# A change to a kernel

A Trainium2 kernel in raw Bass. Each change is traced through the code before it is run; then its result is given, and at the end why.

## The inputs

From the reference program:

~~~python
kernel_name = 'mk_decoder_preln_d2_seqx_r8_0cbc77'
~~~

The reference program's inputs, by name, type and shape:

~~~text
x: float32 [16, 128, 256]
ctx_2048: float32 [16, 128, 256]
L0_attn_w_q: float32 [256, 256]
L0_attn_w_k: float32 [256, 256]
L0_attn_w_v: float32 [256, 256]
L0_attn_w_o: float32 [256, 256]
L0_xattn_w: float32 [256]
L0_xattn_u: float32 [256]
L0_ffn_w1: float32 [704, 256]
L0_ffn_w2: float32 [704, 256]
L0_ffn_w3: float32 [256, 704]
L1_attn_Wq: float32 [256, 256]
L1_attn_Wk: float32 [64, 256]
L1_attn_Wv: float32 [64, 256]
L1_attn_Wo: float32 [256, 256]
L1_xattn_Wq: float32 [512, 256]
L1_xattn_Wk: float32 [256, 64]
L1_xattn_Wv: float32 [256, 64]
L1_xattn_Wsk: float32 [256, 64]
L1_xattn_Wsv: float32 [256, 64]
L1_xattn_Wo: float32 [256, 256]
L1_ffn_W_base: float32 [256, 256]
L1_ffn_b_base: float32 [256]
L1_ffn_A_s: float32 [256, 16]
L1_ffn_B_s: float32 [16, 256]
L1_ffn_A_r: float32 [6, 256, 16]
L1_ffn_B_r: float32 [6, 16, 256]
L1_ffn_W_router: float32 [256, 6]
L1_ffn_b_router: float32 [6]
~~~

## The kernel

This version passes the check below. Parts that the changes do not touch are left out, as marked.

~~~python
from contextlib import ExitStack
import numpy as np
import concourse.bass as bass
from concourse import mybir
F32 = mybir.dt.float32
F16 = mybir.dt.float16
BF16 = mybir.dt.bfloat16
ALU = mybir.AluOpType
ACT = mybir.ActivationFunctionType
AX = mybir.AxisListType
P = 128
NB = 16
C = 256
HID = 704
HPAD = 768
NE, RANK = 6, 16
MAGIC = 12582912.0
LN_EPS = 1e-5
BIG = -1e30
QSCALE8 = float(1.0 / np.sqrt(np.float32(8.0)))
def wait(eng, sem, value):
    if isinstance(value, int):
        if value <= 0:
            return
    else:
        assert value.min_val > 0
    eng.wait_ge(sem, value)
def wait_apart(eng, sem, value, net):
    eng.wait_ge(sem, value)
    eng.memset(net.dve_idle[:], 0.0)
class Chain:
    def __init__(self, eng, sem, done):
        self.eng, self.sem, self.done, self.n = eng, sem, done, 0
    def link(self, ins):
        self.n += 1
        ins.then_inc(self.sem, 1)
        self.eng.wait_ge(self.sem, self.done + self.n)
    def link_apart(self, ins, net):
        self.n += 1
        ins.then_inc(self.sem, 1)
        wait_apart(self.eng, self.sem, self.done + self.n, net)
def clear_semaphores(nc, sems):
    ids = sorted(x.num for x in sems)
    firsts = [n for n in ids if n - 1 not in ids]
    lasts = [n for n in ids if n + 1 not in ids]
    for first, last in zip(firsts, lasts):
        nc.gpsimd.sem_clear(range(first, last + 1))
    nc.all_engine_barrier()
class Net:
    pass
def order(text):
    out = []
    for word in text.split():
        shift = 0
        for sign in "+-":
            if sign in word:
                word, steps_away = word.split(sign)
                shift = int(sign + steps_away)
        name, _, arg = word.partition(".")
        out.append((name, int(arg or 0), shift))
    return out
ORDERS = {
# ... lines 63 to 122 left out
def setup_stage(nc, net, dram):
    with ExitStack() as ctx:
        sums = ctx.enter_context(nc.sbuf_tensor("abs_sums", [P, 7], F32))
        mean = ctx.enter_context(nc.sbuf_tensor("abs_means", [P, 7], F32))
        inv = ctx.enter_context(nc.sbuf_tensor("inv_means", [P, 7], F32))
        wa = ctx.enter_context(nc.sbuf_tensor("w_attn_f32", [P, 2, 4 * C], F32))
        w12 = ctx.enter_context(nc.sbuf_tensor("w12_f32", [P, 2, 2, HPAD], F32))
        w3 = ctx.enter_context(nc.sbuf_tensor("w3_f32", [P, 6, C], F32))
        masks = ctx.enter_context(nc.sbuf_tensor("masks_f32", [P, 5, P], F32))
        ps = ctx.enter_context(nc.psum_tensor("ps_sum", [P, 512], F32))
        sems = []
        def sem(name):
            sems.append(ctx.enter_context(nc.semaphore(name)))
            return sems[-1]
        s_x = sem("x_loaded")
        s_const = sem("const_loaded")
        s_wa = sem("w_attn_loaded")
        s_wf = sem("w_ffn_loaded")
        s_zero = sem("pads_zeroed")
        s_sums = sem("sums_ready")
        s_tot = sem("totals_ready")
        s_ch = sem("setup_dve_chain")
        s_rnd = sem("magic_ready")
        s_tern = sem("ternary_ready")
        ctx.callback(clear_semaphores, nc, sems)
        block = ctx.enter_context(nc.Block())
        consts = [(net.ident[:], dram["ident"]), (net.ident16[:], dram["ident16"]),
                  (masks[:], dram["masks"]), (net.ones[:], dram["ones"]),
                  (net.rope_c[:], dram["rope_c"]), (net.rope_s[:], dram["rope_s"]),
                  (net.w_l1a[:], dram["w_l1a"]), (net.wo_l1a[:], dram["wo_l1a"]),
                  (net.w_l1x_c[:], dram["w_l1x_c"]), (net.w_l1x_x[:], dram["w_l1x_x"]), (net.wo_l1x[:], dram["wo_l1x"]),
                  (net.alibi_q[:], dram["alibi_q"]), (net.alibi_k[:], dram["alibi_k"]),
                  (net.wkv_wu[:], dram["wkv_wu"]), (net.w_moe[:], dram["w_moe"]), (net.b_moe[:], dram["b_moe"]),
                  (net.router_b[:], dram["router_b"]), (net.tri6[:], dram["tri6"])]
        @block.sync
        def _(sp):
            sp.dma_start(wa[:], dram["w_l0"]).then_inc(s_wa, 16)
            for q in range(4):
                sp.dma_start(net.X[:, q * 4 * C:(q + 1) * 4 * C].rearrange("p (b c) -> p b c", c=C),
                             dram["x"][4 * q:4 * q + 4].rearrange("b p c -> p b c")).then_inc(s_x, 16)
            sp.wait_ge(s_zero, 3)
            sp.dma_start(w12[:, :, 0, 0:HID], dram["w1"]).then_inc(s_wf, 16)
            sp.dma_start(w12[:, :, 1, 0:HID], dram["w2"]).then_inc(s_wf, 16)
            sp.dma_start(w3[:, 0:5, :], dram["w3"][0:640].rearrange("(t p) n -> p t n", p=P)).then_inc(s_wf, 16)
            sp.dma_start(w3[0:64, 5, :], dram["w3"][640:704]).then_inc(s_wf, 16)
            for dst, src in consts:
                sp.dma_start(dst, src).then_inc(s_const, 16)
            sp.wait_ge(s_x, 4 * 16)
            sp.wait_ge(s_const, 16 * len(consts))
        @block.gpsimd
        def _(pool):
            pool.memset(w12[:, :, 0, HID:HPAD], 0.0).then_inc(s_zero, 1)
            pool.memset(w12[:, :, 1, HID:HPAD], 0.0).then_inc(s_zero, 1)
            pool.memset(w3[:, 5, :], 0.0).then_inc(s_zero, 1)
            pool.memset(net.mhalf[:], -0.5).then_inc(net.s_ready, 1)
        mats = [(wa[:, :, m * C:(m + 1) * C], net.w_l0[:, :, m * C:(m + 1) * C]) for m in range(4)]
        mats += [(w12[:, :, m, :], net.w12[:, :, m, :]) for m in range(2)] + [(w3[:], net.w3[:])]
        @block.vector
        def _(dve):
            ch = Chain(dve, s_ch, 0)
            dve.wait_ge(s_wa, 16)
            for m, (src, _) in enumerate(mats):
                if m == 4:
                    dve.wait_ge(s_zero, 3)
                    dve.wait_ge(s_wf, 4 * 16)
                dve.tensor_reduce(sums[:, m:m + 1], src, AX.XY, ALU.add, apply_absolute_value=True).then_inc(s_sums, 1)
            dve.wait_ge(s_const, 16 * len(consts))
            dve.tensor_copy(net.identb[:], net.ident[:])
            for dst, heads, m in ((net.cmask[:, 0], 4, 0), (net.cmask[:, 1], 4, 1), (net.xmask[:, 1], 4, 4)):
                dve.tensor_copy(dst.rearrange("p (h k) -> p h k", k=P), masks[:, m].unsqueeze(1).to_broadcast([P, heads, P]))
            dve.tensor_copy(net.xmask[:, 2].rearrange("p (h k) -> p h k", k=64), masks[:, 4, 0:64].unsqueeze(1).to_broadcast([P, 8, 64]))
            for m in range(2):
                dve.tensor_copy(net.xmask[:, 0].rearrange("p (j t e k) -> p j t e k", j=2, t=2, e=2)[:, :, :, m, :],
                                masks[:, 2 + m].rearrange("p (t k) -> p t k", t=2).unsqueeze(1).to_broadcast([P, 2, 2, 64]))
            dve.wait_ge(s_tot, 1)
            ch.link(dve.tensor_scalar(mean[:, 0:4], ps[:, 0:4], 1.0 / (C * C), 1e-5, ALU.mult, ALU.max))
            ch.link(dve.tensor_scalar(mean[:, 4:7], ps[:, 4:7], 1.0 / (C * HID), 1e-8, ALU.mult, ALU.add))
            ch.link(dve.tensor_copy(net.gain_l0[:], mean[:, 0:4]))
            ch.link(dve.reciprocal(inv[:], mean[:]))
            for m, (src, _) in enumerate(mats):
                ch.link(dve.tensor_scalar(src, src, inv[:, m:m + 1], 1.0, ALU.mult, ALU.min))
                dve.tensor_scalar(src, src, -1.0, MAGIC, ALU.max, ALU.add).then_inc(s_rnd, 1)
        @block.tensor
        def _(pe):
            pe.wait_ge(s_sums, 7)
            pe.wait_ge(s_const, 16 * len(consts))
            pe.matmul(ps[:, 0:7], net.ones[:], sums[:], start=True, stop=True).then_inc(s_tot, 1)
        @block.scalar
        def _(act):
            for m, (src, dst) in enumerate(mats):
                act.wait_ge(s_rnd, m + 1)
                act.activation(dst, src, ACT.Copy, bias=-MAGIC).then_inc(s_tern, 1)
            act.wait_ge(s_tern, 7)
class Kind:
    def __init__(self, name):
        self.name = name
        self.l0, self.l1a, self.l1x = name == "l0", name == "l1a", name == "l1x"
# ... lines 220 to 230 left out
        self.mrow = 64 if self.l0 else 32
def looped_iterations(eng, run, first, lo, hi, last):
    for it in range(first, lo):
        run(it, it % 2)
    with eng.Fori(lo, hi - 1, 2) as i:
        run(i, 0)
        run(i + 1, 1)
    for it in range(hi, last + 1):
        run(it, it % 2)
def steps(stage, engine, it, par, n):
    for name, arg, shift in ORDERS[stage, engine]:
        b = it + shift
        if isinstance(it, int) and not 0 <= b < n:
            continue
        yield name, arg, b, (par + shift) % 2
def attention_stage(nc, net, dram, kd):
    with ExitStack() as ctx:
        def sb(name, shape, dt=F32):
            return ctx.enter_context(nc.sbuf_tensor(f"{kd.name}_{name}", shape, dt))
        sems = []
        def sem(name):
            sems.append(ctx.enter_context(nc.semaphore(f"{kd.name}_{name}")))
            return sems[-1]
        X, d, NC_, NST, NQB, NKB, NH, NJ = net.X, kd.d, kd.nc, kd.nst, kd.nqb, kd.nkb, kd.nh, kd.nj
        SLOTS = 2 * kd.per_pv
        banks = [ctx.enter_context(nc.psum_tensor(f"{kd.name}_bank{i}", [P, 512], F32)) for i in range(8)]
# ... lines 257 to 294 left out
        s_const = sem("const_ready")
# ... lines 296 to 333 left out
        s_x = sem("x_updated")
        s_vd = sem("v_moved")
        s_ctx = [sem("ctx_loaded0"), sem("ctx_loaded1")]
        G = kd.groups
        NLO = {"l0": 4, "l1a": 6, "l1x": 12}[kd.name]
        NMD = 2 * NJ
        XC = 2 if kd.l1x else 1
# ... lines 341 to 348 left out
        KX = NKB // 2
        def k_slot(j, t, src=0):
            v = ks[:, j * KX:(j + 1) * KX, 64 * j + 8 * t:64 * j + 8 * t + 8]
            return v.rearrange("p (s e) d -> p s e d", e=XC)[:, :, src, :]
        def group_views(bp, c):
            src = b_proj[c % 2][:].bitcast(F16)
            dst = qt[:, bp, 8 * c:8 * c + 8, :] if c < 2 else kt[:, bp, 8 * c - 16:8 * c - 8, :]
            if kd.l1x and c >= 2:
                return (dst.rearrange("p (y t) (e k) -> p y e t k", t=2, e=2),
                        src.rearrange("p (y e t k) -> p y e t k", e=2, t=2, k=64))
            return dst.rearrange("p x t -> p (x t)"), src
        @block.sync
        def _(sp):
            if kd.l1x:
                sp.dma_start(ctx_in[:, 0, :], dram["ctx"][0]).then_inc(s_ctx[0], 16)
            def run(it, par):
                for piece, c, b, bp in steps(kd.name, "sp", it, par, NB):
                    if piece == "F7" and kd.l1x and not (isinstance(b, int) and b + 1 == NB):
                        wait(sp, s_xtp, b)
                        src = dram["ctx"][bass.ds(b + 1, 1)].rearrange("o p c -> (o p) c")
                        sp.dma_start(ctx_in[:, 1 - bp, :], src).then_inc(s_ctx[1 - bp], 16)
                    if piece == "F8a" and kd.l1x:
                        sp.wait_ge(s_pf, b + 1)
                        wait(sp, s_v, b - 1)
                        for t in range(2):
                            dst, src = slice(64 - 64 * t, 128 - 64 * t), slice(64 * t, 64 * t + 64)
                            col = 448 - 384 * t
                            sp.dma_start(vf[dst, bp, t].rearrange("p g d -> p (g d)"), pf[src, col:col + 64]).then_inc(s_vd, 16)
                    if piece == "M":
                        sp.wait_ge(s_mt, b + 1)
                        for part in range(2):
                            for j in range(NJ):
                                row = 64 * j + kd.mrow + part
                                r0 = part * NH + j * 16
                                sp.dma_start(qt[row:row + 1, bp, :, :], mt[r0:r0 + 16, :]).then_inc(s_md, 16)
            looped_iterations(sp, run, -2, 4, NB - 2, NB + 1)
            sp.wait_ge(s_md, 16 * NMD * NB)
            if kd.l1x:
                sp.wait_ge(s_vd, 32 * NB)
        @block.gpsimd
        def _(pool):
            pool.memset(qs[:], 0.0).then_inc(s_const, 1)
            pool.memset(ks[:], 0.0).then_inc(s_const, 1)
            pool.memset(vs[:], 0.0).then_inc(s_const, 1)
            pool.memset(mm[:], 0.0).then_inc(s_const, 1)
            pool.wait_ge(s_const, 4)
            if kd.l0:
                pool.memset(ks[:, :, 64:66], 1.0).then_inc(s_const, 1)
            else:
                for j in range(2):
                    pool.memset(ks[:, j * KX:(j + 1) * KX, 64 * j + 32:64 * j + 34], 1.0).then_inc(s_const, 1)
                if kd.l1x:
                    for j in range(2):
                        pool.tensor_copy(qs[:, :, 64 * j + 34:64 * j + 40], net.alibi_q[:, :, j, :]).then_inc(s_const, 1)
                        pool.tensor_copy(ks[:, j * KX:(j + 1) * KX, 64 * j + 34:64 * j + 40],
                                         net.alibi_k[:]).then_inc(s_const, 1)
            pool.memset(vs[:].rearrange("p b g (t e) -> p b (g t) e", e=32)[:, :, :, d:d + 1], 1.0).then_inc(s_const, 1)
            def run(it, par):
                for piece, c, b, bp in steps(kd.name, "pool", it, par, NB):
                    if piece == "F1":
                        pool.wait_ge(s_var, b + 1)
                        pool.tensor_tensor(rstd[:, bp, :], ve[:, bp, :], net.mhalf[:], ALU.pow).then_inc(s_rstd, 1)
                    elif piece == "V":
                        pool.wait_ge(s_rope if kd.l0 else s_lo, (1 if kd.l0 else NLO) * (b + 1))
                        wait(pool, s_pv, (b - 1) * kd.npv)
                        if kd.l1x:
                            pool.wait_ge(s_vd, 32 * (b + 1))
                        for t in range(tiles):
                            one = net.ones[:, 0:1].unsqueeze(2).to_broadcast([P, nvs, d])
                            ins = pool.tensor_tensor(vs[:, bp, :, 32 * t:32 * t + d], vf[:, bp, t], one, ALU.mult)
                        ins.then_inc(s_v, 1)
            looped_iterations(pool, run, -2, 4, NB - 2, NB + 1)
        @block.vector
        def _(dve):
            dve.wait_ge(s_const, n_const)
            def quant_scale(ch, src, s4):
                ch.link(dve.tensor_reduce(s4[:, 0:1], src, AX.X, ALU.max, apply_absolute_value=True))
                ch.link(dve.tensor_scalar(s4[:, 1:2], s4[:, 0:1], 1e-5, 1.0 / 127.0, ALU.max, ALU.mult))
                ch.link(dve.reciprocal(s4[:, 2:3], s4[:, 1:2]))
            def run(it, par):
                for piece, c, b, bp in steps(kd.name, "dve", it, par, NB):
                    xb = X[:, bass.ds(b * C, C)]
                    if piece == "F1":
                        ch = Chain(dve, s_f1, b * 2)
                        ch.link_apart(dve.bn_stats(stats[:], xb), net)
                        ch.link(dve.bn_aggr(mv[:, bp, :], stats[:]))
                        dve.tensor_scalar(ve[:, bp, :], mv[:, bp, 1:2], LN_EPS, None, ALU.add).then_inc(s_var, 1)
                    elif piece == "F3":
                        dve.wait_ge(s_rstd, b + 1)
                        if kd.l0:
# ... lines 439 to 442 left out
                            ch.link(dve.tensor_scalar(tq[:], xn[:], amax[:, bp, 2:3], 127.0, ALU.mult, ALU.min))
                            dve.tensor_scalar(tq[:], tq[:], -128.0, MAGIC, ALU.max, ALU.add).then_inc(s_xn, 1)
                        else:
                            wait(dve, s_xtp, b)
                            dve.tensor_scalar(xn[:], xb, mv[:, bp, 0:1], rstd[:, bp, :], ALU.subtract,
                                              ALU.mult).then_inc(s_xn, 1)
                    elif piece == "F8a":
# ... lines 450 to 460 left out
                        elif kd.l1a:
# ... lines 462 to 467 left out
                            dve.tensor_tensor(qkf[:].rearrange("p (h d) -> p h d", d=8), r1[:], r2[:],
                                              ALU.add).then_inc(s_f8, 1)
                            dve.tensor_copy(vf[:, bp, 0], pj[:, 320:384].rearrange("p (g d) -> p g d", d=8)).then_inc(s_lo, 1)
                        else:
# ... lines 472 to 508 left out
                    elif piece == "S":
# ... lines 510 to 516 left out
                        else:
                            v = nm[:].rearrange("p (j x) -> p x j", j=2)
                            dst, src = v[:, c, :], ps[:].rearrange("p (j k) -> p j k", j=2)
                        dve.tensor_reduce(dst, src, AX.X, ALU.max, negate=True).then_inc(s_max, 1)
                    elif piece == "M":
                        ch = Chain(dve, s_mch, b * 1)
# ... lines 523 to 542 left out
                    elif piece == "T3" and kd.l0:
# ... lines 544 to 546 left out
                        ch.link(dve.tensor_scalar(o[:], o[:], omax[:, 2:3], 127.0, ALU.mult, ALU.min))
                        dve.tensor_scalar(o[:], o[:], -128.0, MAGIC, ALU.max, ALU.add).then_inc(s_t3r, 1)
                        ch.link(dve.tensor_scalar(so[:], net.gain_l0[:, 3:4], omax[:, 1:2], None, ALU.mult))
                    elif piece == "T5":
                        dve.wait_ge(s_y, b + 1)
                        if kd.l0:
                            dve.scalar_tensor_tensor(out=xb, in0=b_tail[:, 256:512], scalar=so[:], in1=xb,
                                                     op0=ALU.mult, op1=ALU.add).then_inc(s_x, 1)
                        else:
                            dve.tensor_tensor(xb, b_tail[:, 256:512], xb, ALU.add).then_inc(s_x, 1)
            looped_iterations(dve, run, -2, 4, NB - 2, NB + 1)
            dve.wait_ge(s_x, NB)
        @block.scalar
        def _(act):
            act.wait_ge(s_const, n_const)
            def run(it, par):
                for piece, c, b, bp in steps(kd.name, "act", it, par, NB):
                    if piece == "F3" and kd.l0:
                        act.wait_ge(s_xn, b + 1)
                        wait(act, s_xtp, b)
                        act.activation(xq[:], tq[:], ACT.Copy, bias=-MAGIC).then_inc(s_xq, 1)
                    elif piece == "F5":
                        act.wait_ge(s_xtp, b + 1)
# ... lines 570 to 577 left out
                    elif piece == "F8a":
                        wait(act, s_g, b * G)
                        pj = b_proj[0]
                        if kd.l0:
                            act.wait_ge(s_rope, b + 1)
                            for n in range(2):
                                src = pj[:, 256 * n:256 * n + 256].rearrange("p (h d) -> p h d", d=16)
                                src = src.unsqueeze(2).to_broadcast([P, 16, 2, 16])
                                dst = q_slots[:, :, 0:2, :] if n == 0 else k_slots[:, :, 0:4:2, :]
                                act.activation(dst, src, ACT.Copy, scale=sc[:, bp, n:n + 1]).then_inc(s_hi, 1)
                        else:
                            if kd.l1a:
# ... lines 590 to 628 left out
                    elif piece == "T3" and kd.l0:
                        act.wait_ge(s_t3r, b + 1)
                        wait(act, s_t4, b)
                        act.activation(oq[:], o[:], ACT.Copy, bias=-MAGIC).then_inc(s_oq, 1)
                    elif piece == "T4":
                        act.wait_ge(s_t4, b + 1)
# ... lines 635 to 639 left out
        def _(pe):
            pe.wait_ge(s_const, n_const)
            def run(it, par):
                for piece, c, b, bp in steps(kd.name, "pe", it, par, NB):
# ... lines 644 to 719 left out
                    elif piece == "M":
                        pe.wait_ge(s_mm, b + 1)
                        pe.transpose(b_s[0][:, 0:64].bitcast(F16), mm[:], net.ident16[:]).then_inc(s_mtp, 1)
                    elif piece == "ST":
                        if c == 0:
# ... lines 725 to 758 left out
                        def probs(k):
                            return prob[:, (bp * NST + kd.per_pv * c + k) % SLOTS, :]
# ... lines 761 to 776 left out
                    elif piece == "T1":
                        pe.wait_ge(s_oe, b * kd.nf + c + 1)
                        wait(pe, s_t2, b * kd.nf + c)
                        if c == 0:
                            wait(pe, s_x, b)
                        for r in range(4):
                            ins = pe.transpose(b_tail[:, P * r:P * r + P], ots[:, bp, c, P * r:P * r + P], net.ident[:])
# ... lines 784 to 802 left out
def mix_stage(nc, net, dram):
    NP, W, NM = NB // 2, 2 * P, HPAD // P
    with ExitStack() as ctx:
        def sb(name, shape, dt=F32):
            return ctx.enter_context(nc.sbuf_tensor(f"mix_{name}", shape, dt))
        sems = []
        def sem(name):
            sems.append(ctx.enter_context(nc.semaphore(f"mix_{name}")))
            return sems[-1]
        X = net.X
        banks = [ctx.enter_context(nc.psum_tensor(f"mix_bank{i}", [P, 512], F32)) for i in range(8)]
# ... lines 814 to 834 left out
        s_c, s_ctx = sem("consts"), [sem("ctx_loaded0"), sem("ctx_loaded1")]
# ... lines 836 to 844 left out
        s_y, s_x = sem("y_ready"), sem("x_updated")
# ... lines 846 to 848 left out
        def flat(t):
            return t.rearrange("p h t -> p (h t)")
        def loop(eng, run):
            looped_iterations(eng, run, -2, 2, NP - 2, NP)
        @block.sync
        def _(sp):
            for c in range(2):
                sp.dma_start(ctx_in[:, c, :], dram["ctx"][c]).then_inc(s_ctx[c], 16)
            def run(it, par):
                for piece, c, i, ip in steps("mix", "sp", it, par, NP):
                    if piece == "W3" and not (isinstance(i, int) and i + 1 == NP):
                        n = 2 * i + c
                        sp.wait_ge(s_wtr, n + 1)
                        src = dram["ctx"][bass.ds(n + 2, 1)].rearrange("o p c -> (o p) c")
                        sp.dma_start(ctx_in[:, c, :], src).then_inc(s_ctx[c], 16)
            loop(sp, run)
        @block.gpsimd
        def _(pool):
            for c in range(2):
                pool.memset(om[:, c, :, 0:1], -1e38).then_inc(s_c, 1)
                pool.memset(kx[:, c, :, 0:1], -1e38).then_inc(s_c, 1)
            pool.memset(wx[:, :, 0:1], -1e38).then_inc(s_c, 1)
            pool.memset(st[:, :, 0:1], 0.0).then_inc(s_c, 1)
            def run(it, par):
                for piece, c, i, ip in steps("mix", "pool", it, par, NP):
                    n = 2 * i + c
                    if piece == "W1":
                        pool.wait_ge(s_var, n + 1)
                        pool.tensor_tensor(w_rstd[:, c, :], w_ve[:, c, :], net.mhalf[:], ALU.pow).then_inc(s_rstd, 1)
                    elif piece == "W5":
                        prev, now = om[:, c, :, 0:P], om[:, c, :, 1:P + 1]
                        pool.wait_ge(s_om, n + 1)
                        wait(pool, s_ex, n - 1)
                        pool.tensor_tensor(dif[:, c, 0], prev, now, ALU.subtract)
                        pool.tensor_tensor(dif[:, c, 1], kx[:, c, :, 1:P + 1], now, ALU.subtract)
                        pool.wait_ge(s_nm, n + 1)
                        pool.tensor_tensor(dif[:, c, 2], prev, nmax[:, c], ALU.subtract).then_inc(s_da, 1)
                    elif piece == "W7":
                        pool.wait_ge(s_ex, n + 1)
                        v = flat(vv[:, c])
                        pool.tensor_tensor(ex[:, c, 1], ex[:, c, 2], v, ALU.mult).then_inc(s_e2v, 1)
                        pool.tensor_tensor(ex[:, c, 4], ex[:, c, 5], v, ALU.mult).then_inc(s_ev, 1)
                    elif piece == "G1":
                        pool.wait_ge(s_gv, n + 1)
                        pool.tensor_tensor(g_rstd[:, c, :], g_ve[:, c, :], net.mhalf[:], ALU.pow).then_inc(s_gr, 1)
            loop(pool, run)
        @block.vector
        def _(dve):
            dve.wait_ge(s_c, 6)
            for h in range(2):
                ins = dve.tensor_copy(wx[:, h, 1:P + 1], w[:, h:h + 1].to_broadcast([P, P]))
            ins.then_inc(s_c, 1)
            dve.wait_ge(s_c, 7)
            def norm_stats(ch, xb, stats, mv, ve):
                ch.link_apart(dve.bn_stats(stats[:], xb), net)
                ch.link(dve.bn_aggr(mv, stats[:]))
                return dve.tensor_scalar(ve, mv[:, 1:2], LN_EPS, None, ALU.add)
            def run(it, par):
                for piece, c, i, ip in steps("mix", "dve", it, par, NP):
# ... lines 908 to 916 left out
                    elif piece == "W4":
                        dve.wait_ge(s_kv, n + 1)
                        wait(dve, s_da, n - 1)
                        dve.tensor_tensor_scan(flat(om[:, c])[:, 1:2 * P + 2], flat(wx[:])[:, 1:2 * P + 2],
                                               flat(kx[:, c])[:, 1:2 * P + 2], -1e38, ALU.add, ALU.max).then_inc(s_om, 1)
                    elif piece == "W5":
                        dve.wait_ge(s_om, n + 1)
                        dve.tensor_tensor(nmax[:, c], ku[:, c], om[:, c, :, 0:P], ALU.max).then_inc(s_nm, 1)
                        dve.wait_ge(s_nm, n + 1)
                        wait(dve, s_ex, n - 1)
# ... lines 927 to 933 left out
                    elif piece == "W9":
# ... lines 935 to 938 left out
                        dve.wait_ge(s_ev, n + 1)
                        dve.tensor_tensor(nd[:, c], nd[:, c], ex[:, c, 4:6], ALU.add).then_inc(s_nd, 1)
                    elif piece == "W10":
                        dve.wait_ge(s_nd, n + 1)
                        dve.reciprocal(nd[:, c, 1], nd[:, c, 1]).then_inc(s_rec, 1)
                        dve.wait_ge(s_rec, n + 1)
                        wait(dve, s_wy, n - 1)
                        dve.tensor_tensor(yt[:, c], nd[:, c, 0], nd[:, c, 1], ALU.mult).then_inc(s_yt, 1)
                    elif piece == "W11":
                        dve.wait_ge(s_wy, n + 1)
                        dve.tensor_tensor(xb, b_wy[:, 0:C], xb, ALU.add).then_inc(s_wx, 1)
                    elif piece == "G1":
                        wait_apart(dve, s_wx, n + 1, net)
# ... lines 952 to 961 left out
                    elif piece == "HA":
# ... lines 963 to 965 left out
                        dve.scalar_tensor_tensor(out=hf[:, m % 2, :], in0=th[:, m % 2, :], scalar=1.0,
                                                 in1=b_h[m % 3][:, W:2 * W], op0=ALU.add, op1=ALU.mult).then_inc(s_hf, 1)
                    elif piece == "HB":
                        m, done = c, i * NM + c
                        dve.wait_ge(s_hh, done + 1)
                        dve.tensor_tensor(hp[:, ip, 1, m, :], hf[:, m % 2, :], hp[:, ip, 0, m, :], ALU.subtract).then_inc(s_hl, 1)
                    elif piece == "D":
                        dve.wait_ge(s_y, i + 1)
                        xb = X[:, bass.ds(i * 2 * C, 2 * C)]
                        dve.scalar_tensor_tensor(out=xb, in0=b_y[:], scalar=0.5, in1=xb, op0=ALU.mult, op1=ALU.add).then_inc(s_x, 1)
            loop(dve, run)
            dve.wait_ge(s_x, NP)
        @block.scalar
        def _(act):
            def run(it, par):
                for piece, c, i, ip in steps("mix", "act", it, par, NP):
                    n = 2 * i + c
                    if piece == "W3":
                        act.wait_ge(s_wtr, n + 1)
                        wait(act, s_ev, n - 1)
                        for h in range(2):
                            act.activation(ku[:, c, h, :], b_kv[c][:, P * h:P * h + P], ACT.Identity, bias=u[:, h:h + 1])
                        act.copy(kx[:, c, :, 1:P + 1], b_kv[c][:, 0:C].rearrange("p (h t) -> p h t", h=2))
                        act.copy(flat(vv[:, c]), b_kv[c][:, C:2 * C]).then_inc(s_kv, 1)
                    elif piece == "W6":
                        act.wait_ge(s_da, n + 1)
                        act.wait_ge(s_de, n + 1)
                        wait(act, s_yt, n - 1)
                        for h in range(2):
                            act.activation(ex[:, c, 0, P * h:P * h + P], dif[:, c, 0, h, :], ACT.Exp, bias=w[:, h:h + 1])
                        act.activation(ex[:, c, 2:4], dif[:, c, 1:3].rearrange("p a h t -> p a (h t)"), ACT.Exp)
                        act.activation(ex[:, c, 5], flat(dif[:, c, 3]), ACT.Exp).then_inc(s_ex, 1)
                    elif piece == "G3":
                        act.wait_ge(s_tr, i + 1)
                        wait(act, s_h, (i - 1) * NM)
                        act.copy(xp[:, ip, 0].rearrange("p a t -> p (a t)"), b_x[:]).then_inc(s_xh, 1)
                    elif piece == "HA":
                        m, done = c, i * NM + c
                        act.wait_ge(s_h, done + 1)
                        wait(act, s_hf, done - 1)
                        act.activation(th[:, m % 2, :], b_h[m % 3][:, 0:W], ACT.Tanh, scale=0.5).then_inc(s_th, 1)
                    elif piece == "HB":
                        m, done = c, i * NM + c
                        act.wait_ge(s_hf, done + 1)
                        if m == 0:
                            wait(act, s_y, i - 1)
                        act.copy(hp[:, ip, 0, m, :], hf[:, m % 2, :]).then_inc(s_hh, 1)
            loop(act, run)
        @block.tensor
        def _(pe):
            def run(it, par):
                for piece, c, i, ip in steps("mix", "pe", it, par, NP):
                    n = 2 * i + c
                    if piece == "W3":
                        pe.wait_ge(s_ctx[c], 16 * i + 16)
                        wait(pe, s_kv, n - 1)
                        for a in range(2):
                            pe.transpose(b_kv[c][:, C + P * a:C + P * a + P], ctx_in[:, c, P * a:P * a + P], net.ident[:])
                        pe.wait_ge(s_wxn, n + 1)
                        for a in range(2):
                            ins = pe.transpose(b_kv[c][:, P * a:P * a + P], w_xn[:, c, P * a:P * a + P], net.ident[:])
                        ins.then_inc(s_wtr, 1)
                    elif piece == "W11":
                        pe.wait_ge(s_yt, n + 1)
                        wait(pe, s_wx, n)
                        for h in range(2):
                            ins = pe.transpose(b_wy[:, P * h:P * h + P], yt[:, c, P * h:P * h + P], net.ident[:])
                        ins.then_inc(s_wy, 1)
                    elif piece == "G3":
                        pe.wait_ge(s_gxn, 2 * i + 2)
                        wait(pe, s_xl, i)
                        for j in range(2):
                            for a in range(2):
                                ins = pe.transpose(b_x[:, W * a + P * j:W * a + P * j + P], g_xn[:, j, P * a:P * a + P], net.ident[:])
                        ins.then_inc(s_tr, 1)
                    elif piece == "HA":
                        m, done = c, i * NM + c
                        if m == 0:
                            pe.wait_ge(s_xh, i + 1)
                            pe.wait_ge(s_xl, i + 1)
                        wait(pe, s_hf, done - 2)
                        for v in range(2):
                            for k in range(4):
                                ins = pe.matmul(b_h[m % 3][:, W * v:W * v + W], net.w12[:, k % 2, v, P * m:P * m + P],
                                                xp[:, ip, k // 2, k % 2, :], start=k == 0, stop=k == 3)
                        ins.then_inc(s_h, 1)
                    elif piece == "D":
                        pe.wait_ge(s_hh, (i + 1) * NM)
                        pe.wait_ge(s_hl, (i + 1) * NM)
                        wait(pe, s_x, i)
                        for j in range(2):
                            for k in range(2 * NM):
                                ins = pe.matmul(b_y[:, C * j:C * j + C], hp[:, ip, k // NM, k % NM, P * j:P * j + P],
                                                net.w3[:, k % NM, :], start=k == 0, stop=k == 2 * NM - 1)
                        ins.then_inc(s_y, 1)
            loop(pe, run)
def moe_stage(nc, net, dram):
    NL = RANK * (NE + 1)
    with ExitStack() as ctx:
        def sb(name, shape, dt=F32):
            return ctx.enter_context(nc.sbuf_tensor(f"moe_{name}", shape, dt))
        sems = []
        def sem(name):
            sems.append(ctx.enter_context(nc.semaphore(f"moe_{name}")))
            return sems[-1]
        X = net.X
        b_x = ctx.enter_context(nc.psum_tensor("moe_ps_xT", [P, 512], F32))
        b_d = [ctx.enter_context(nc.psum_tensor(f"moe_down{i}", [P, 512], F32)) for i in range(4)]
        b_t = ctx.enter_context(nc.psum_tensor("moe_hT", [P, 512], F32))
# ... lines 1075 to 1083 left out
        s_c = sem("consts")
# ... lines 1085 to 1091 left out
        def loop(eng, run):
            looped_iterations(eng, run, -2, 4, NB - 2, NB + 1)
        @block.sync
        def _(sp):
            def run(it, par):
                for piece, _, b, bp in steps("moe", "sp", it, par, NB):
                    if piece == "UP":
                        sp.wait_ge(s_o, b + 1)
                        sp.dma_start(dram["out"][bass.ds(b, 1)].rearrange("o p c -> (o p) c"), outb[:, bp, :]).then_inc(s_st[bp], 16)
            loop(sp, run)
            for q in range(2):
                sp.wait_ge(s_st[q], 16 * NB // 2)
        @block.gpsimd
        def _(pool):
            pool.memset(hw[:], 0.0).then_inc(s_c, 1)
            pool.wait_ge(s_c, 1)
            pool.memset(hw[:, NL:NL + 1], 1.0).then_inc(s_c, 1)
            def run(it, par):
                for piece, _, b, bp in steps("moe", "pool", it, par, NB):
                    if piece == "LN":
                        pool.wait_ge(s_var, b + 1)
                        pool.tensor_tensor(rstd[:, bp, :], ve[:, bp, :], net.mhalf[:], ALU.pow).then_inc(s_rstd, 1)
            loop(pool, run)
        @block.vector
        def _(dve):
            dve.wait_ge(s_c, 2)
            def run(it, par):
                for piece, _, b, bp in steps("moe", "dve", it, par, NB):
                    xb = X[:, bass.ds(b * C, C)]
                    down = b_d[bp]
                    if piece == "LN":
                        ch = Chain(dve, s_lnc, b * 2)
                        ch.link_apart(dve.bn_stats(stats[:], xb), net)
                        ch.link(dve.bn_aggr(mv[:, bp, :], stats[:]))
                        dve.tensor_scalar(ve[:, bp, :], mv[:, bp, 1:2], LN_EPS, None, ALU.add).then_inc(s_var, 1)
                    elif piece == "XN":
                        dve.wait_ge(s_rstd, b + 1)
                        wait(dve, s_tr, b)
                        dve.tensor_scalar(xn[:], xb, mv[:, bp, 0:1], rstd[:, bp, :], ALU.subtract, ALU.mult).then_inc(s_xn, 1)
                    elif piece == "LOGIT":
                        dve.wait_ge(s_d, b + 1)
                        wait(dve, s_eg, b)
                        ch = Chain(dve, s_g1, b * 1)
                        ch.link(dve.tensor_tensor(lg[:], down[:, NL:NL + NE], net.router_b[:], ALU.add))
                        dve.tensor_reduce(nmx[:], lg[:], AX.X, ALU.max, negate=True).then_inc(s_lg, 1)
                    elif piece == "GATE":
                        dve.wait_ge(s_eg, b + 1)
                        ch = Chain(dve, s_g2, b * 7)
                        ch.link(dve.reciprocal(rs[:], sm[:]))
                        ch.link(dve.tensor_scalar(gate[:], eg[:], rs[:], None, ALU.mult))
                        other = gate[:].unsqueeze(1).to_broadcast([P, NE, NE])
                        own = gate[:].unsqueeze(2).to_broadcast([P, NE, NE])
                        dve.tensor_tensor(above[:], other, own, ALU.is_gt)
                        ch.link(dve.tensor_tensor(equal[:], other, own, ALU.is_equal))
                        ch.link(dve.tensor_tensor(equal[:], equal[:], net.tri6[:], ALU.mult))
                        ch.link(dve.tensor_tensor(above[:], above[:], equal[:], ALU.add))
                        ch.link(dve.tensor_reduce(rank[:], above[:], AX.X, ALU.add))
                        ch.link(dve.scalar_tensor_tensor(out=sel[:], in0=rank[:], scalar=1.5, in1=gate[:], op0=ALU.is_lt, op1=ALU.mult))
                    elif piece == "LORA":
                        wait(dve, s_ht, b)
                        dve.tensor_copy(hw[:, 0:RANK], down[:, 0:RANK])
                        dve.tensor_tensor(hw[:, RANK:NL].rearrange("p (e r) -> p e r", r=RANK),
                                          down[:, RANK:NL].rearrange("p (e r) -> p e r", r=RANK),
                                          sel[:].unsqueeze(2).to_broadcast([P, NE, RANK]), ALU.mult).then_inc(s_hw, 1)
                    elif piece == "UP":
                        dve.wait_ge(s_up, b + 1)
                        wait(dve, s_st[bp], 8 * b - 8 * bp)
                        dve.tensor_tensor(outb[:, bp, :], b_d[2 + bp][:, 0:C], xb, ALU.add).then_inc(s_o, 1)
            loop(dve, run)
            dve.wait_ge(s_o, NB)
        @block.scalar
        def _(act):
            def run(it, par):
                for piece, _, b, bp in steps("moe", "act", it, par, NB):
                    if piece == "TR":
                        act.wait_ge(s_tr, b + 1)
                        wait(act, s_d, b)
                        act.copy(xt[:].rearrange("p a t -> p (a t)"), b_x[:, 0:C]).then_inc(s_xt, 1)
                    elif piece == "LOGIT":
                        act.wait_ge(s_lg, b + 1)
                        act.activation(eg[:], lg[:], ACT.Exp, bias=nmx[:], accum_out=sm[:]).then_inc(s_eg, 1)
                    elif piece == "LORA":
                        act.wait_ge(s_ht, b + 1)
                        wait(act, s_up, b)
                        act.copy(hwt[:], b_t[:, 0:P]).then_inc(s_hwt, 1)
            loop(act, run)
        @block.tensor
        def _(pe):
            def run(it, par):
                for piece, _, b, bp in steps("moe", "pe", it, par, NB):
                    if piece == "TR":
                        pe.wait_ge(s_xn, b + 1)
                        wait(pe, s_xt, b)
                        for a in range(2):
                            ins = pe.transpose(b_x[:, P * a:P * a + P], xn[:, P * a:P * a + P], net.ident[:])
                        ins.then_inc(s_tr, 1)
                    elif piece == "DOWN":
                        pe.wait_ge(s_xt, b + 1)
                        wait(pe, s_hw, b - 1)
                        wait(pe, s_o, b - 1)
                        for a in range(2):
                            pe.matmul(b_d[bp][:, 0:NL + NE], xt[:, a, :], net.w_moe[:, a, 0:NL + NE], start=a == 0, stop=a == 1)
                        for a in range(2):
                            ins = pe.matmul(b_d[2 + bp][:, 0:C], xt[:, a, :], net.w_moe[:, a, NL + NE:NL + NE + C],
                                            start=a == 0, stop=False, skip_group_check=True)
                        ins.then_inc(s_d, 1)
                    elif piece == "LORA":
                        pe.wait_ge(s_hw, b + 1)
                        wait(pe, s_hwt, b)
                        pe.transpose(b_t[:, 0:P], hw[:], net.ident[:]).then_inc(s_ht, 1)
                    elif piece == "UP":
                        pe.wait_ge(s_hwt, b + 1)
                        pe.matmul(b_d[2 + bp][:, 0:C], hwt[:], net.b_moe[:], start=False, stop=True,
                                  skip_group_check=True).then_inc(s_up, 1)
            loop(pe, run)
def build(nc, dram):
    with ExitStack() as ctx:
        net = Net()
        def sb(name, shape, dt=F32):
            return ctx.enter_context(nc.sbuf_tensor(name, shape, dt))
        net.X = sb("x_residual", [P, NB * C])
        net.ident, net.identb, net.ident16 = sb("ident", [P, P]), sb("ident_bf16", [P, P], BF16), sb("ident_f16", [P, P], F16)
        net.xmask, net.cmask = sb("window_masks", [P, 3, 512], BF16), sb("causal_masks", [P, 2, 512], BF16)
        net.ones, net.mhalf = sb("ones", [P, P]), sb("minus_half", [P, 1])
        net.rope_c, net.rope_s = sb("rope_cos", [P, 40, 8]), sb("rope_sin", [P, 40, 8])
        net.w_l0, net.gain_l0 = sb("w_l0_ternary", [P, 2, 4 * C], F16), sb("gain_l0", [P, 4])
        net.w12, net.w3 = sb("w12_ternary", [P, 2, 2, HPAD], F16), sb("w3_ternary", [P, HPAD // P, C], F16)
        net.w_l1a, net.wo_l1a = sb("w_l1a", [P, 2, 384]), sb("wo_l1a", [P, 2, C])
        net.w_l1x_c, net.w_l1x_x, net.wo_l1x = sb("w_l1x_ctx", [P, 2, 384]), sb("w_l1x_x", [P, 2, 384]), sb("wo_l1x", [P, 2, C])
        net.alibi_q, net.alibi_k = sb("alibi_q", [P, 16, 2, 6], F16), sb("alibi_k", [P, 8, 6], F16)
        net.wkv_wu = sb("wkv_w_u", [P, 4])
        net.w_moe, net.b_moe = sb("w_moe", [P, 2, RANK * (NE + 1) + NE + C]), sb("b_moe", [P, C])
        net.router_b, net.tri6 = sb("router_bias", [P, NE]), sb("lower_index", [P, NE, NE])
        net.dve_idle = sb("dve_idle", [P, 1])
        net.s_ready = ctx.enter_context(nc.semaphore("net_ready"))
        setup_stage(nc, net, dram)
        attention_stage(nc, net, dram, Kind("l0"))
        mix_stage(nc, net, dram)
        attention_stage(nc, net, dram, Kind("l1a"))
        attention_stage(nc, net, dram, Kind("l1x"))
        moe_stage(nc, net, dram)
def shape_constants():
# ... lines 1234 to 1240 left out
    masks = np.stack([cmask, cmask.T, win[0], win[1], tile], 1)
# ... lines 1242 to 1245 left out
    rope_c = np.concatenate([cos, cos], 1)[:, None, :] * qk
    rope_s = np.concatenate([-sin, sin], 1)[:, None, :] * qk
    slopes = np.power(2.0, -8.0 * np.arange(32, dtype=np.float32) / 32).astype(np.float32)
    def parts(a):
        out = []
        for _ in range(3):
            h = a.astype(np.float16)
            out.append(h)
            a = (a - h.astype(np.float64))
        return np.stack(out, -1)
    head = np.array([[4 * (2 * s + j) + r for j in range(2)] for s in range(4) for r in range(4)])
    sl = slopes[head].astype(np.float64)
    alibi_q = np.concatenate([parts(-sl[None] * t[:, None, None].astype(np.float64)),
                              np.broadcast_to(parts(sl)[None], (P, 16, 2, 3))], -1)
    alibi_k = np.concatenate([np.ones((P, 8, 3)), np.broadcast_to(t[:, None, None], (P, 8, 3))], -1)
    tri6 = np.tril(np.ones((NE, NE), np.float32), -1)
# ... lines 1262 to 1268 left out
def kernel(**inputs):
# ... lines 1270 to 1272 left out
    def half(w):
        return w.reshape(2, P, -1).transpose(1, 0, 2)
    def q_order(w):
        return w.reshape(-1, 4, 2, 4, 8).transpose(0, 1, 3, 2, 4).reshape(-1, C)
    def k_order(w):
        return w.reshape(-1, 4, 2, 8).transpose(0, 2, 1, 3).reshape(-1, 64)
    def o_order(w):
        return w.reshape(2, 4, 4, 8, C).transpose(0, 2, 1, 3, 4).reshape(C, C)
# ... lines 1281 to 1301 left out
    dram = {k[:-3]: nc.dram_tensor(k, v.shape, mybir.dt.from_np(v.dtype), kind="ExternalInput").ap()
            for k, v in arrays.items()}
    dram["out"] = nc.dram_tensor("out_dram", (NB, P, C), F32, kind="ExternalOutput").ap()
# ... lines 1305 to 1307 left out
~~~

## The check

Each version is built for the chip and then run in the instruction-level simulator with its race detector on. The run must end, and the outputs must be finite and agree with the reference within bounds. A version can fail by a data race, a semaphore race, a deadlock, NaN or inf, wrong values, a read of memory that it has not written, or a refusal by the build. The simulator fills memory that was never written with NaN and refuses most reads of bytes that still belong to an earlier tile.

## Change 1, to the kernel above

~~~diff
--- before.py
+++ after.py
@@ -134,7 +134,6 @@
         def sem(name):
             sems.append(ctx.enter_context(nc.semaphore(name)))
             return sems[-1]
-        s_x = sem("x_loaded")
         s_const = sem("const_loaded")
         s_wa = sem("w_attn_loaded")
         s_wf = sem("w_ffn_loaded")
@@ -146,28 +145,20 @@
         s_tern = sem("ternary_ready")
         ctx.callback(clear_semaphores, nc, sems)
         block = ctx.enter_context(nc.Block())
-        consts = [(net.ident[:], dram["ident"]), (net.ident16[:], dram["ident16"]),
-                  (masks[:], dram["masks"]), (net.ones[:], dram["ones"]),
-                  (net.rope_c[:], dram["rope_c"]), (net.rope_s[:], dram["rope_s"]),
-                  (net.w_l1a[:], dram["w_l1a"]), (net.wo_l1a[:], dram["wo_l1a"]),
-                  (net.w_l1x_c[:], dram["w_l1x_c"]), (net.w_l1x_x[:], dram["w_l1x_x"]), (net.wo_l1x[:], dram["wo_l1x"]),
-                  (net.alibi_q[:], dram["alibi_q"]), (net.alibi_k[:], dram["alibi_k"]),
-                  (net.wkv_wu[:], dram["wkv_wu"]), (net.w_moe[:], dram["w_moe"]), (net.b_moe[:], dram["b_moe"]),
-                  (net.router_b[:], dram["router_b"]), (net.tri6[:], dram["tri6"])]
+        consts = [(net.ones[:], dram["ones"]), (net.ident[:], dram["ident"]), (net.ident16[:], dram["ident16"]),
+                  (masks[:], dram["masks"])]
         @block.sync
         def _(sp):
             sp.dma_start(wa[:], dram["w_l0"]).then_inc(s_wa, 16)
-            for q in range(4):
-                sp.dma_start(net.X[:, q * 4 * C:(q + 1) * 4 * C].rearrange("p (b c) -> p b c", c=C),
-                             dram["x"][4 * q:4 * q + 4].rearrange("b p c -> p b c")).then_inc(s_x, 16)
+            sp.dma_start(*consts[0]).then_inc(s_const, 16)
+            net.load_x(sp, 0)
             sp.wait_ge(s_zero, 3)
             sp.dma_start(w12[:, :, 0, 0:HID], dram["w1"]).then_inc(s_wf, 16)
             sp.dma_start(w12[:, :, 1, 0:HID], dram["w2"]).then_inc(s_wf, 16)
             sp.dma_start(w3[:, 0:5, :], dram["w3"][0:640].rearrange("(t p) n -> p t n", p=P)).then_inc(s_wf, 16)
             sp.dma_start(w3[0:64, 5, :], dram["w3"][640:704]).then_inc(s_wf, 16)
-            for dst, src in consts:
+            for dst, src in consts[1:]:
                 sp.dma_start(dst, src).then_inc(s_const, 16)
-            sp.wait_ge(s_x, 4 * 16)
             sp.wait_ge(s_const, 16 * len(consts))
         @block.gpsimd
         def _(pool):
@@ -180,12 +171,24 @@
         @block.vector
         def _(dve):
             ch = Chain(dve, s_ch, 0)
+            def ternary(first, last):
+                ch.link(dve.reciprocal(inv[:, first:last], mean[:, first:last]))
+                for m in range(first, last):
+                    src = mats[m][0]
+                    ch.link(dve.tensor_scalar(src, src, inv[:, m:m + 1], 1.0, ALU.mult, ALU.min))
+                    dve.tensor_scalar(src, src, -1.0, MAGIC, ALU.max, ALU.add).then_inc(s_rnd, 1)
+            def abs_sums(first, last):
+                for m in range(first, last):
+                    dve.tensor_reduce(sums[:, m:m + 1], mats[m][0], AX.XY, ALU.add, apply_absolute_value=True).then_inc(s_sums, 1)
             dve.wait_ge(s_wa, 16)
-            for m, (src, _) in enumerate(mats):
-                if m == 4:
-                    dve.wait_ge(s_zero, 3)
-                    dve.wait_ge(s_wf, 4 * 16)
-                dve.tensor_reduce(sums[:, m:m + 1], src, AX.XY, ALU.add, apply_absolute_value=True).then_inc(s_sums, 1)
+            abs_sums(0, 4)
+            dve.wait_ge(s_tot, 1)
+            ch.link(dve.tensor_scalar(mean[:, 0:4], ps[:, 0:4], 1.0 / (C * C), 1e-5, ALU.mult, ALU.max))
+            dve.tensor_copy(net.gain_l0[:], mean[:, 0:4])
+            ternary(0, 4)
+            dve.wait_ge(s_zero, 3)
+            dve.wait_ge(s_wf, 4 * 16)
+            abs_sums(4, 7)
             dve.wait_ge(s_const, 16 * len(consts))
             dve.tensor_copy(net.identb[:], net.ident[:])
             for dst, heads, m in ((net.cmask[:, 0], 4, 0), (net.cmask[:, 1], 4, 1), (net.xmask[:, 1], 4, 4)):
@@ -194,19 +197,17 @@
             for m in range(2):
                 dve.tensor_copy(net.xmask[:, 0].rearrange("p (j t e k) -> p j t e k", j=2, t=2, e=2)[:, :, :, m, :],
                                 masks[:, 2 + m].rearrange("p (t k) -> p t k", t=2).unsqueeze(1).to_broadcast([P, 2, 2, 64]))
-            dve.wait_ge(s_tot, 1)
-            ch.link(dve.tensor_scalar(mean[:, 0:4], ps[:, 0:4], 1.0 / (C * C), 1e-5, ALU.mult, ALU.max))
+            dve.wait_ge(s_tot, 2)
             ch.link(dve.tensor_scalar(mean[:, 4:7], ps[:, 4:7], 1.0 / (C * HID), 1e-8, ALU.mult, ALU.add))
-            ch.link(dve.tensor_copy(net.gain_l0[:], mean[:, 0:4]))
-            ch.link(dve.reciprocal(inv[:], mean[:]))
-            for m, (src, _) in enumerate(mats):
-                ch.link(dve.tensor_scalar(src, src, inv[:, m:m + 1], 1.0, ALU.mult, ALU.min))
-                dve.tensor_scalar(src, src, -1.0, MAGIC, ALU.max, ALU.add).then_inc(s_rnd, 1)
+            ternary(4, 7)
         @block.tensor
         def _(pe):
+            pe.wait_ge(s_sums, 4)
+            pe.wait_ge(s_const, 16)
+            pe.matmul(ps[:, 0:4], net.ones[:], sums[:, 0:4], start=True, stop=True).then_inc(s_tot, 1)
             pe.wait_ge(s_sums, 7)
-            pe.wait_ge(s_const, 16 * len(consts))
-            pe.matmul(ps[:, 0:7], net.ones[:], sums[:], start=True, stop=True).then_inc(s_tot, 1)
+            pe.wait_ge(s_rnd, 4)
+            pe.matmul(ps[:, 4:7], net.ones[:], sums[:, 4:7], start=True, stop=True).then_inc(s_tot, 1)
         @block.scalar
         def _(act):
             for m, (src, dst) in enumerate(mats):
@@ -359,6 +360,11 @@
             return dst.rearrange("p x t -> p (x t)"), src
         @block.sync
         def _(sp):
+            if kd.l0:
+                for q in range(1, 4):
+                    net.load_x(sp, q)
+                for dst, src in net.late_loads:
+                    sp.dma_start(dst, src).then_inc(net.s_late, 16)
             if kd.l1x:
                 sp.dma_start(ctx_in[:, 0, :], dram["ctx"][0]).then_inc(s_ctx[0], 16)
             def run(it, par):
@@ -429,6 +435,8 @@
                 for piece, c, b, bp in steps(kd.name, "dve", it, par, NB):
                     xb = X[:, bass.ds(b * C, C)]
                     if piece == "F1":
+                        if kd.l0 and isinstance(b, int) and b in (0, 4):
+                            dve.wait_ge(net.s_x, 16 if b == 0 else 4 * 16)
                         ch = Chain(dve, s_f1, b * 2)
                         ch.link_apart(dve.bn_stats(stats[:], xb), net)
                         ch.link(dve.bn_aggr(mv[:, bp, :], stats[:]))
@@ -864,6 +872,7 @@
             loop(sp, run)
         @block.gpsimd
         def _(pool):
+            pool.wait_ge(net.s_late, 16 * len(net.late_loads))
             for c in range(2):
                 pool.memset(om[:, c, :, 0:1], -1e38).then_inc(s_c, 1)
                 pool.memset(kx[:, c, :, 0:1], -1e38).then_inc(s_c, 1)
@@ -894,6 +903,7 @@
             loop(pool, run)
         @block.vector
         def _(dve):
+            dve.wait_ge(net.s_late, 16 * len(net.late_loads))
             dve.wait_ge(s_c, 6)
             for h in range(2):
                 ins = dve.tensor_copy(wx[:, h, 1:P + 1], w[:, h:h + 1].to_broadcast([P, P]))
@@ -977,6 +987,7 @@
             dve.wait_ge(s_x, NP)
         @block.scalar
         def _(act):
+            act.wait_ge(net.s_late, 16 * len(net.late_loads))
             def run(it, par):
                 for piece, c, i, ip in steps("mix", "act", it, par, NP):
                     n = 2 * i + c
@@ -1013,6 +1024,7 @@
             loop(act, run)
         @block.tensor
         def _(pe):
+            pe.wait_ge(net.s_late, 16 * len(net.late_loads))
             def run(it, par):
                 for piece, c, i, ip in steps("mix", "pe", it, par, NP):
                     n = 2 * i + c
@@ -1224,6 +1236,18 @@
         net.router_b, net.tri6 = sb("router_bias", [P, NE]), sb("lower_index", [P, NE, NE])
         net.dve_idle = sb("dve_idle", [P, 1])
         net.s_ready = ctx.enter_context(nc.semaphore("net_ready"))
+        net.s_x = ctx.enter_context(nc.semaphore("x_loaded"))
+        net.s_late = ctx.enter_context(nc.semaphore("late_loads_done"))
+        net.late_loads = [(net.wkv_wu[:], dram["wkv_wu"]), (net.rope_c[:], dram["rope_c"]), (net.rope_s[:], dram["rope_s"]),
+                          (net.w_l1a[:], dram["w_l1a"]), (net.wo_l1a[:], dram["wo_l1a"]),
+                          (net.w_l1x_c[:], dram["w_l1x_c"]), (net.w_l1x_x[:], dram["w_l1x_x"]), (net.wo_l1x[:], dram["wo_l1x"]),
+                          (net.alibi_q[:], dram["alibi_q"]), (net.alibi_k[:], dram["alibi_k"]),
+                          (net.w_moe[:], dram["w_moe"]), (net.b_moe[:], dram["b_moe"]),
+                          (net.router_b[:], dram["router_b"]), (net.tri6[:], dram["tri6"])]
+        def load_x(sp, q):
+            sp.dma_start(net.X[:, q * 4 * C:(q + 1) * 4 * C].rearrange("p (b c) -> p b c", c=C),
+                         dram["x"][4 * q:4 * q + 4].rearrange("b p c -> p b c")).then_inc(net.s_x, 16)
+        net.load_x = load_x
         setup_stage(nc, net, dram)
         attention_stage(nc, net, dram, Kind("l0"))
         mix_stage(nc, net, dram)
~~~

### Trace

1. Hunks in order.
 - Setup semaphores: the local `s_x` ("x_loaded") goes.
 - Setup `consts`: cut from 18 entries to 4, with `ones` first.
 - Setup sync: `ones` is issued early on `s_const`, `net.load_x(sp, 0)` replaces four loads, and the wait on x is dropped.
 - Setup vector: helpers `ternary` and `abs_sums`; matrices 0-3 are finished before matrices 4-6.
 - Setup tensor: one matmul into `ps[:, 0:7]` becomes two, into `ps[:, 0:4]` and `ps[:, 4:7]`.
 - Attention l0: SP issues x quarters 1-3 and 14 late loads on `net.s_late`; the vector piece F1 waits on `net.s_x`.
 - Mix: pool, vector, scalar and tensor each wait for `net.s_late`.
 - `build`: new `net.s_x`, `net.s_late`, `late_loads`, `load_x`.

2. New names. `net.s_x`, `net.s_late`, `net.late_loads` and `net.load_x` are all set on `net` before `setup_stage` is called. The 4 remaining consts plus 14 late loads make the 18 earlier entries: wkv_wu, two rope, two l1a, three l1x, two alibi, two moe, router_b and tri6 are 14. No load is lost.

3. Setup vector chain. `Chain(dve, s_ch, 0)` counts up continuously: the mean of 0:4 is link 1, the reciprocal of 0:4 link 2, the first-step scalings of m=0..3 links 3-6, the mean of 4:7 link 7, the reciprocal link 8, the scalings links 9-11. Does a read follow an unlinked write? `gain_l0` is copied from `mean[:, 0:4]` after link 1, and its own result is read only in later stages. `mean[:, 4:7]` is linked before its reciprocal. Each second `tensor_scalar` on `src` follows a linked first one. The values closing this are consecutive.

4. Overwriting `wa` in place after `abs_sums(0, 4)`. The vector engine waits for `s_tot` 1, which PE posts after `pe.wait_ge(s_sums, 4)`, so all four reductions have completed. The same holds for matrices 4-6 through `s_tot` 2 and `s_sums` 7. Can `s_tot` 1 be met by the wrong matmul? The second matmul waits for `s_rnd` 4, which the vector engine posts after passing that wait. Ordered.

5. PSUM bank of `ps`. Matmul 2 has `start=True` and clears written-bits over the bank; the Trainium skill's PSUM page says that bits, not data, are cleared and that a same-bank access by two engines at once is an error. Vector reads `ps[:, 0:4]` in link 1, before `s_rnd` reaches 4, and `pe.wait_ge(s_rnd, 4)` precedes matmul 2. The read of `ps[:, 4:7]` follows `s_tot` 2. No collision.

6. Deadlock in the new order? Vector for matrices 0-3 needs `s_wa` 16 and `s_tot` 1. PE needs `s_sums` 4 and `s_const` 16. SP's only wait before the remaining loads is `s_zero` 3, set by three pool memsets with no waits. Scalar takes `s_rnd` 1..7 in turn. No cycle.

7. PE's constant wait: `pe.wait_ge(s_const, 16)` guards `net.ones` in matmul 1. Who can raise `s_const`? SP issues
 `sp.dma_start(*consts[0]).then_inc(s_const, 16)`, then x quarter 0, then after `s_zero` 3 the four `s_wf` loads, then `for dst, src in consts[1:]: sp.dma_start(dst, src).then_inc(s_const, 16)`.
 Between the first and the others SP never waits for `s_const`. `s_zero` comes from pool and says nothing of the `ones` transfer. So up to four transfers, a total of 64, are in flight on one semaphore while PE asks for 16. Is PE's wait perhaps certain to be passed before the later ones are issued? PE waits first for `s_sums` 4, which needs the `wa` load and four reductions; SP is not held by any of that.

8. Does queue order settle step 7? The Trainium skill's DMA page says completion is not FIFO per issuing engine, that each of up to 16 engines posts its own +1, and that two in-flight DMAs sharing a semaphore let a wait pass before the earlier one has fully landed. With, say, 12 increments from `ones` and 4 from `ident`, `s_const` is 16 and matmul 1 may read unfinished `ones`. Before the change, each wait on `s_const` asked for the full total of 16 × 18, which no partial mix can meet. The later waits for 64 (`16 * len(consts)`) stay sound.

9. The x loads. Setup no longer waits for x: SP ends setup after `s_const` 64 only. No wait on `net.s_x` itself comes before l0's SP issues quarters 1, 2 and 3 on the same `net.s_x`. Vector at b=0 does `dve.wait_ge(net.s_x, 16 ...)`. Does any line put quarter 0's completion ahead of the later quarters? SP has no wait on `net.s_x` in setup or in l0; `s_const` 64 counts other transfers, though strongly ordered increments behind it might already cover quarter 0. If they do not, 16 may again be a mix of quarters 0 and 1, and `bn_stats` on blocks 0-3 could read X before it lands. At b=4 the wait is 64, all four loads, which is exact.

10. Is b==4 seen as an integer? F1's shift sits in the left-out ORDERS. The prologue runs it = -2..3, so block 0 can start at it = -2 only with a shift of +2, giving b=4 at it=2, a Python integer. The shift itself is not shown.

11. Late loads. 14 × 16 = 224 on `net.s_late`; nothing else increments it, and each mix wait asks for 224. Printed uses of the moved buffers are in l1a/l1x, mix and moe, all after mix's waits; `rope` with 40 heads of 8 matches the l1a width 320. Parts of l0's F8a are left out. `net.ones` and the identities, which l0 reads, remain in setup's waited `consts`. Neither `net.s_x` nor `net.s_late` is in a list that `clear_semaphores` clears, and each is used for one pass.

12. Weighing. Compute order, PSUM and late loads close. Two prefix waits remain: `s_const` 16 in setup, on a semaphore with later unordered DMA increments, and `net.s_x` 16 at l0's first block, which is in doubt. The first is met in setup. The race detector should report it as a wait that different increments can satisfy; the resulting unordered read of `ones` is a consequence. The residual chance is that the simulator treats one queue's completions as ordered, against the page, or that a timed order satisfies it. Forecast: a semaphore race on `s_const`, with `net.s_x` behind it.

Verdict before the run: it fails with a semaphore race (chance of passing: 15 in 100).

### Result

The version failed with a semaphore race.

~~~text
SemaphoreRace: PE (I-126) waits for semaphore $103 const_loaded >= 16, which can be met by SP (I-53) (incremented it to 16) and also by SP (I-62) (incremented it to 64): on hardware the wait may pass after either.
~~~

## Trying a fix

Steps 7 and 8 found this fault: the PE wait for `const_loaded` ($103) >= 16 can be met by SP I-53, which brings it to 16, or I-62, at 64. `ones` needs its own count; step 9's quarter 0 is given one too, since step 9 leaves it in doubt.

~~~diff
--- before.py
+++ after.py
@@ -136,4 +136,5 @@
             return sems[-1]
         s_const = sem("const_loaded")
+        s_ones = sem("ones_loaded")
         s_wa = sem("w_attn_loaded")
         s_wf = sem("w_ffn_loaded")
@@ -146,10 +147,10 @@
         ctx.callback(clear_semaphores, nc, sems)
         block = ctx.enter_context(nc.Block())
-        consts = [(net.ones[:], dram["ones"]), (net.ident[:], dram["ident"]), (net.ident16[:], dram["ident16"]),
+        consts = [(net.ident[:], dram["ident"]), (net.ident16[:], dram["ident16"]),
                   (masks[:], dram["masks"])]
         @block.sync
         def _(sp):
             sp.dma_start(wa[:], dram["w_l0"]).then_inc(s_wa, 16)
-            sp.dma_start(*consts[0]).then_inc(s_const, 16)
+            sp.dma_start(net.ones[:], dram["ones"]).then_inc(s_ones, 16)
             net.load_x(sp, 0)
             sp.wait_ge(s_zero, 3)
@@ -158,5 +159,5 @@
             sp.dma_start(w3[:, 0:5, :], dram["w3"][0:640].rearrange("(t p) n -> p t n", p=P)).then_inc(s_wf, 16)
             sp.dma_start(w3[0:64, 5, :], dram["w3"][640:704]).then_inc(s_wf, 16)
-            for dst, src in consts[1:]:
+            for dst, src in consts:
                 sp.dma_start(dst, src).then_inc(s_const, 16)
             sp.wait_ge(s_const, 16 * len(consts))
@@ -204,5 +205,5 @@
         def _(pe):
             pe.wait_ge(s_sums, 4)
-            pe.wait_ge(s_const, 16)
+            pe.wait_ge(s_ones, 16)
             pe.matmul(ps[:, 0:4], net.ones[:], sums[:, 0:4], start=True, stop=True).then_inc(s_tot, 1)
             pe.wait_ge(s_sums, 7)
@@ -437,5 +438,5 @@
                     if piece == "F1":
                         if kd.l0 and isinstance(b, int) and b in (0, 4):
-                            dve.wait_ge(net.s_x, 16 if b == 0 else 4 * 16)
+                            dve.wait_ge(net.s_x0 if b == 0 else net.s_x, 16 if b == 0 else 3 * 16)
                         ch = Chain(dve, s_f1, b * 2)
                         ch.link_apart(dve.bn_stats(stats[:], xb), net)
@@ -1237,4 +1238,5 @@
         net.dve_idle = sb("dve_idle", [P, 1])
         net.s_ready = ctx.enter_context(nc.semaphore("net_ready"))
+        net.s_x0 = ctx.enter_context(nc.semaphore("x_first_loaded"))
         net.s_x = ctx.enter_context(nc.semaphore("x_loaded"))
         net.s_late = ctx.enter_context(nc.semaphore("late_loads_done"))
@@ -1247,5 +1249,5 @@
         def load_x(sp, q):
             sp.dma_start(net.X[:, q * 4 * C:(q + 1) * 4 * C].rearrange("p (b c) -> p b c", c=C),
-                         dram["x"][4 * q:4 * q + 4].rearrange("b p c -> p b c")).then_inc(net.s_x, 16)
+                         dram["x"][4 * q:4 * q + 4].rearrange("b p c -> p b c")).then_inc(net.s_x0 if q == 0 else net.s_x, 16)
         net.load_x = load_x
         setup_stage(nc, net, dram)
~~~

`s_ones` and `net.s_x0` each receive one DMA's 16, so neither wait has a second way to be met. `consts` shrinks to three, making its waits 48, and `net.s_x` totals 48 for quarters 1 to 3. Two more semaphores are needed, which should fit. The remaining risk lies in left-out lines: F1's shift, so that block 4 is seen as an integer, and any use of a late-loaded table in l0. Passing is likely. Chance of passing: 86 in 100.

The patched version passed the check.

The run confirms that the patched version passes the check; it was not run on a chip. The patch cures the fault: the `ones` load and x quarter 0 each have their own semaphore, and the new order of loads and compute stays. It gives up no overlap and costs two more semaphores. The `net.s_x0` hunks were not tested alone, so the run does not prove that they were needed.

## Why change 1 failed

The deciding rule is in the message and in the Trainium skill's DMA page: each engine posts its own +1, so while a second DMA on the same semaphore is in flight, a wait for the first one's 16 can pass before that load has fully landed. Before the change PE asked for 16 × 18 = 288, the full total.

By the same page a chip could be harmed: matmul 1 could read unfinished `ones` and scale the first four matrices wrongly (not run; the loads issued between may make it rarer).

The trace in hindsight. Steps 7 and 8 decided it, and both hold. Recounted: 4 + 14 = 18 constants, links 1 to 11 and 14 × 16 = 224 also hold. Step 9's wait on `net.s_x` for 16, with four loads on that semaphore, is not in the message. In the patched version quarter 0 has `net.s_x0`, waited to 16, and quarters 1 to 3 have `net.s_x`, waited to 48. Whether the old wait would hurt a chip stays open: strongly ordered increments behind the `s_const` 64 wait might already cover quarter 0. Step 10 rests on the left-out ORDERS, and step 11 partly on left-out F8a lines; the pass agrees with both. The first result settles the doubt in step 12 for this wait: the checker does not take the shared queue as ordering the increments on `s_const`.

To carry over. When a change makes a consumer wait for only the first of several DMA loads on one semaphore, check that nothing issues the later loads until that wait has passed or the loads that it counts have completed; otherwise give that load a semaphore of its own, or wait for the full total of the loads that may be in flight.
